# A change to a kernel

A Trainium2 kernel in Tile. Each change is traced through the code before it is run; then its result is given, and at the end why.

## The reference

~~~python
import numpy as np
import jax
import jax.numpy as jnp
def _softmax(x, axis=-1):
    return jax.nn.softmax(x, axis=axis)
def _gelu(x):
    return jax.nn.gelu(x, approximate=True)
def _silu(x):
    return jax.nn.silu(x)
def _sigmoid(x):
    return jax.nn.sigmoid(x)
def _layernorm(x, axis=-1, eps=1e-05):
    m = jnp.mean(x, axis=axis, keepdims=True)
    v = jnp.var(x, axis=axis, keepdims=True)
    return (x - m) / jnp.sqrt(v + eps)
def _scatter_add(tgt, idx, src, axis=0):
    return tgt.at[idx].add(src)
def _segment_sum(src, seg, n):
    return jax.ops.segment_sum(src, seg, n)
kernel_name = 'mk_gnn_resnorm_d2_gnn_r16_efde8f'
def setup_inputs(seed: int=0):
    np.random.seed(seed)
    _w = jnp.asarray
    def _rec_inputs():
        import jax
        import jax.numpy as jnp
        _gk = jax.random.key(seed)
        x = -6.415e-05 + 1 * jax.random.normal(jax.random.fold_in(_gk, 1), (625, 1024), jnp.float32)
        src = jax.random.randint(jax.random.fold_in(_gk, 2), (20000,), 0, 625, jnp.int32)
        dst = jax.random.randint(jax.random.fold_in(_gk, 3), (20000,), 0, 625, jnp.int32)
        _o = jnp.argsort(dst, stable=True)
        src = src[_o]
        dst = dst[_o]
        edge_type_8 = jax.random.randint(jax.random.fold_in(_gk, 13), (20000,), 0, 8, jnp.int32)
        return (x, src, dst, edge_type_8)
    x, src, dst, edge_type_8 = _rec_inputs()
    def _L0_gnn_setup():
        import jax, jax.numpy as jnp
        import numpy as np
        NEG_SLOPE = 0.1
        EPS = 1e-05
        key = jax.random.key(seed)
        k1, k2, k3, k4, k5 = jax.random.split(key, 5)
        N, E, DIN, DOUT = (625, 10000, 1024, 1024)
        x = jax.random.normal(k1, (N, DIN), dtype=jnp.float32)
        W = jax.random.normal(k2, (DIN, DOUT), dtype=jnp.float32) * 0.02
        a = jax.random.normal(k3, (1, 2 * DOUT), dtype=jnp.float32) * 0.02
        src = jax.random.randint(k4, (E,), 0, N, dtype=jnp.int64)
        dst = jax.random.randint(k5, (E,), 0, N, dtype=jnp.int64)
        return {'x': x, 'W': W, 'a': a, 'src': src, 'dst': dst}
    _L0_gnn_all = _L0_gnn_setup()
    _L0_gnn_in = {k: v for k, v in _L0_gnn_all.items() if k in ('W', 'a')}
    del _L0_gnn_all
    def _L1_gnn_setup():
        import jax, jax.numpy as jnp
        import numpy as np
        N, D, R, E = (625, 1024, 8, 5000)
        def _rgcn(x, edge_index, edge_type, weight, root, bias):
            src, dst = (edge_index[0], edge_index[1])
            msgs = x[src]
            out = x @ root + bias
            n = x.shape[0]
            for r in range(weight.shape[0]):
                mask = (edge_type == r).astype(x.dtype)
                sums = jax.ops.segment_sum(msgs * mask[:, None], dst, num_segments=n)
                cnt = jax.ops.segment_sum(mask, dst, num_segments=n)
                mean = sums / jnp.maximum(cnt, 1.0)[:, None]
                out = out + mean @ weight[r]
            return out
        key = jax.random.key(seed)
        ks = jax.random.split(key, 8)
        s = 1.0 / np.sqrt(D)
        x = jax.random.normal(ks[0], (N, D), dtype=jnp.float32)
        edge_index = jax.random.randint(ks[1], (2, E), 0, N, dtype=jnp.int64)
        edge_type = jax.random.randint(ks[2], (E,), 0, R, dtype=jnp.int64)
        weight = jax.random.normal(ks[3], (R, D, D), dtype=jnp.float32) * s
        root = jax.random.normal(ks[4], (D, D), dtype=jnp.float32) * s
        bias = jnp.zeros((D,), dtype=jnp.float32)
        w_gate = jax.random.normal(ks[5], (2 * D, D), dtype=jnp.float32) * (1.0 / np.sqrt(2 * D))
        b_gate = jnp.zeros((D,), dtype=jnp.float32)
        return {'x': x, 'edge_index': edge_index, 'edge_type': edge_type, 'weight': weight, 'root': root, 'bias': bias, 'w_gate': w_gate, 'b_gate': b_gate}
    _L1_gnn_all = _L1_gnn_setup()
    _L1_gnn_in = {k: v for k, v in _L1_gnn_all.items() if k in ('weight', 'root', 'bias', 'w_gate', 'b_gate')}
    del _L1_gnn_all
    return {'x': x, 'src': src, 'dst': dst, 'edge_type_8': edge_type_8, 'L0_gnn_W': _L0_gnn_in['W'], 'L0_gnn_a': _L0_gnn_in['a'], 'L1_gnn_weight': _L1_gnn_in['weight'], 'L1_gnn_root': _L1_gnn_in['root'], 'L1_gnn_bias': _L1_gnn_in['bias'], 'L1_gnn_w_gate': _L1_gnn_in['w_gate'], 'L1_gnn_b_gate': _L1_gnn_in['b_gate']}
def reference(x, src, dst, edge_type_8, L0_gnn_W, L0_gnn_a, L1_gnn_weight, L1_gnn_root, L1_gnn_bias, L1_gnn_w_gate, L1_gnn_b_gate):
    import jax
    import jax.numpy as jnp
    def _L0_gnn_ref(x, W, a, src, dst):
        import jax, jax.numpy as jnp
        import numpy as np
        NEG_SLOPE = 0.1
        EPS = 1e-05
        N = x.shape[0]
        d = W.shape[1]
        h = x @ W
        a_l, a_r = (a[0, :d], a[0, d:])
        al = h @ a_l
        ar = h @ a_r
        e = jnp.exp(-jax.nn.leaky_relu(al[src] + ar[dst], negative_slope=NEG_SLOPE))
        rowsum = jax.ops.segment_sum(e, src, num_segments=N)
        h_prime = jax.ops.segment_sum(e[:, None] * h[dst], src, num_segments=N)
        h_prime = h_prime / (rowsum[:, None] + EPS)
        return jax.nn.elu(h_prime)
    def _L1_gnn_ref(x, edge_index, edge_type, weight, root, bias, w_gate, b_gate):
        import jax, jax.numpy as jnp
        import numpy as np
        N, D, R, E = (625, 1024, 8, 5000)
        def _rgcn(x, edge_index, edge_type, weight, root, bias):
            src, dst = (edge_index[0], edge_index[1])
            msgs = x[src]
            out = x @ root + bias
            n = x.shape[0]
            for r in range(weight.shape[0]):
                mask = (edge_type == r).astype(x.dtype)
                sums = jax.ops.segment_sum(msgs * mask[:, None], dst, num_segments=n)
                cnt = jax.ops.segment_sum(mask, dst, num_segments=n)
                mean = sums / jnp.maximum(cnt, 1.0)[:, None]
                out = out + mean @ weight[r]
            return out
        u = _rgcn(x, edge_index, edge_type, weight, root, bias)
        z = jnp.concatenate([u, x], axis=1) @ w_gate + b_gate
        h = jnp.tanh(u) * z + x * (1.0 - z)
        return h
    edge_index = jnp.stack([src, dst])
    x = _layernorm(x + _L0_gnn_ref(x, L0_gnn_W, L0_gnn_a, src, dst), axis=-1)
    x = _layernorm(x + _L1_gnn_ref(x, edge_index, edge_type_8, L1_gnn_weight, L1_gnn_root, L1_gnn_bias, L1_gnn_w_gate, L1_gnn_b_gate), axis=-1)
    return x
_drawn_inputs = setup_inputs
def setup_inputs(seed=0):
    import zlib
    import numpy as np
    out = dict(_drawn_inputs(seed))
    spreads = {'L1_gnn_bias': (0.0, 0.1), 'L1_gnn_b_gate': (0.0, 0.1)}
    factors = {}
    for name, (base, spread) in spreads.items():
        noise = np.random.default_rng([zlib.crc32(name.encode()), seed]).standard_normal(out[name].shape)
        drawn = base * np.exp(spread * noise) if base else spread * noise
        out[name] = jnp.asarray(drawn.astype(out[name].dtype))
    for name, factor in factors.items():
        out[name] = (out[name] * factor).astype(out[name].dtype)
    return out
~~~

## The kernel

This version passes the check below. Parts that the changes do not touch are left out, as marked.

~~~python
import math
from contextlib import ExitStack
import concourse.bass as bass
import concourse.tile as tile
from concourse import mybir
from concourse.bass import ds
from concourse.masks import make_identity
from concourse._compat import with_exitstack
F32 = mybir.dt.float32
F16 = mybir.dt.float16
BF16 = mybir.dt.bfloat16
I32 = mybir.dt.int32
I16 = mybir.dt.int16
AF = mybir.ActivationFunctionType
OP = mybir.AluOpType
AX = mybir.AxisListType
N, D, R, E = 625, 1024, 8, 20000
P = 125
NT = N // P
KC = D // 128
HALF = D // 2
# ... lines 22 to 25 left out
EPS = 1e-5
# ... lines 27 to 44 left out
):
    nc = tc.nc
    const = ctx.enter_context(tc.tile_pool(name="const", bufs=1))
# ... lines 48 to 50 left out
    small = ctx.enter_context(tc.tile_pool(name="small", bufs=4))
    ps = ctx.enter_context(tc.tile_pool(name="ps", bufs=4, space=bass.MemoryType.PSUM))
    psw = ctx.enter_context(tc.tile_pool(name="psw", bufs=2, space=bass.MemoryType.PSUM))
    def bank(name):
        return ps.tile([128, 512], F32, tag="bank", name=name)
# ... lines 56 to 82 left out
    ident = const.tile([128, 128], F32, name="ident")
    make_identity(nc, ident)
    ones = const.tile([128, 128], F32, name="ones")
# ... lines 86 to 100 left out
    before = const.tile([128, 128], BF16, name="before")
# ... lines 102 to 118 left out
    with tc.tile_pool(name="ep", bufs=1) as ep, tc.tile_pool(name="eo", bufs=4) as eo:
# ... lines 120 to 124 left out
        nc.vector.tensor_scalar(st, srcf, float(P), None, op0=OP.is_ge)
# ... lines 126 to 174 left out
        nc.vector.tensor_tensor(slot3, run, base.unsqueeze(2).to_broadcast([P, NB, EC]), op=OP.add)
# ... lines 176 to 209 left out
    al = const.tile([P, NT], F32, name="al")
    ar = const.tile([P, NT], F32, name="ar")
    with tc.tile_pool(name="scores", bufs=2) as scores:
# ... lines 213 to 220 left out
    with tc.tile_pool(name="cp", bufs=4) as cp:
# ... lines 222 to 241 left out
    def layernorm(dst_t, src_t):
# ... lines 243 to 245 left out
        mv = small.tile([P, 2], F32, name="mv")
        nc.vector.bn_aggr(mv, stats.rearrange("p g s -> p (g s)"))
        rstd = small.tile([P, 1], F32, name="rstd")
# ... lines 249 to 251 left out
    with tc.tile_pool(name="l0", bufs=1) as l0:
# ... lines 253 to 256 left out
        ar_b = l0.tile([P, NT, P], F32, name="ar_b")
        nc.scalar.copy(ar_b, p_ar[:P, :NT * 128].rearrange("p (t n) -> p t n", t=NT)[:, :, :P])
        ar_b = ar_b.rearrange("p t n -> p (t n)")
        attT = l0.tile([P, NT, N], F32, name="attT")
        rsum = l0.tile([P, NT], F32, name="rsum")
        with tc.tile_pool(name="l0a", bufs=2) as l0w:
            for t in range(NT):
                c = l0w.tile([P, N], F32, name="c")
                nc.vector.tensor_reduce(
                    c, counts[:, t * R * N:(t + 1) * R * N].rearrange("p (r n) -> p n r", r=R),
                    axis=AX.X, op=OP.add)
# ... lines 268 to 275 left out
                for g, js in enumerate(((0, 1, 2), (3, 4))):
                    p = bank(f"patt_{t}_{g}")
                    for i, j in enumerate(js):
                        nc.tensor.transpose(p[:P, i * P:(i + 1) * P], att[:, j * P:(j + 1) * P], ident[:P, :P])
# ... lines 280 to 282 left out
        nc.vector.tensor_scalar(rinv, rsum, EPS, None, op0=OP.add)
        nc.vector.reciprocal(rinv, rinv)
        with tc.tile_pool(name="l0e", bufs=2) as l0w:
            for t in range(NT):
                for half in range(2):
                    cols = slice(half * HALF, (half + 1) * HALF)
                    p = bank(f"phh_{t}_{half}")
# ... lines 290 to 292 left out
                    v = l0w.tile([P, HALF], F32, name="v")
                    nc.vector.tensor_scalar(v, p[:P, :], rinv[:, t:t + 1], None, op0=OP.mult)
                    m = l0w.tile([P, HALF], F32, name="m")
# ... lines 296 to 303 left out
    bias_row = load_row(bias, "bias_row")
    u = nodes.tile([P, NT, D], F32, tag="h", name="u")
    for half in range(2):
        cols = slice(half * HALF, (half + 1) * HALF)
        w = load_w(root, half, f"root_{half}")
        for t in range(NT):
            p = bank(f"pr_{half}_{t}")
            product(p, lambda k: x1T[:, k, :], w, t)
            nc.vector.tensor_add(u[:, t, cols], p[:P, :], bias_row[:, cols])
    l1 = ctx.enter_context(tc.tile_pool(name="l1", bufs=1))
    for r in range(R):
        cf = [l1.tile([P, N], F32, tag="cf", name=f"cf_{r}_{t}", bufs=5) for t in range(NT)]
        for t in range(NT):
            nc.scalar.copy(cf[t], count(t, r))
        p = wide(f"pn_{r}")
        for c0, c1 in BANKS:
            for t in range(NT):
                nc.tensor.matmul(p[:, c0:c1], ones[:P, :], cf[t][:, c0:c1],
                                 start=(t == 0), stop=(t == NT - 1))
        inv = l1.tile([128, N], F32, tag="inv", name=f"inv_{r}")
        nc.vector.tensor_scalar(inv, p[:, :N], 1.0, None, op0=OP.max)
        nc.vector.reciprocal(inv, inv)
        mean = []
        for k in range(KC):
            p = wide(f"pm_{r}_{k}")
            for c0, c1 in BANKS:
                for t in range(NT):
                    nc.tensor.matmul(p[:, c0:c1], x_sb[:, t, k * 128:(k + 1) * 128], cf[t][:, c0:c1],
                                     start=(t == 0), stop=(t == NT - 1))
            m = l1.tile([128, N], F32, tag="mean", name=f"mean_{r}_{k}", bufs=8)
            nc.vector.tensor_tensor(m, p[:, :N], inv, op=OP.mult)
            mean.append(m)
        for half in range(2):
            cols = slice(half * HALF, (half + 1) * HALF)
            w = load_w(weight[r], half, f"w_{r}_{half}")
            for t in range(NT):
                p = bank(f"pu_{r}_{half}_{t}")
# ... lines 341 to 344 left out
    for k in range(KC):
        p = wide(f"puT_{k}")
        for t in range(NT):
            nc.tensor.transpose(p[:, t * 128:t * 128 + P], u[:, t, k * 128:(k + 1) * 128], ident[:P, :P])
        nc.scalar.copy(uT[k].rearrange("q (t n) -> q t n", t=NT),
                       p[:, :NT * 128].rearrange("q (t n) -> q t n", t=NT)[:, :, :P])
    for half in range(2):
        cols = slice(half * HALF, (half + 1) * HALF)
        wx = load_w(w_gate[D:, :], half, f"wgx_{half}")
        wu = load_w(w_gate[:D, :], half, f"wgu_{half}")
        for t in range(NT):
            p = bank(f"pz_{half}_{t}")
            product(p, lambda k: x1T[:, k, :], wx, t, stop=False)
            product(p, lambda k: uT[k], wu, t, start=False)
            z = l1.tile([P, HALF], F32, tag="z", name=f"z_{half}_{t}", bufs=2)
# ... lines 360 to 369 left out
ST = 5
TN = N // ST
SP = ST * 128
BLOCK = 32
NBLOCK = E // BLOCK
GCOLS = 12
NG = -(-TN // GCOLS)
NGS = ST * NG
TR = ST * R
LO = 128
ONE = TN + 1
# ... lines 381 to 386 left out
EPS12 = 2.0 ** -12
# ... lines 388 to 390 left out
def windows(nd):
    def most(d):
        return E / N * d + 4.5 * math.sqrt(E / N * d)
    def least(d):
        return E / N * d - 4.5 * math.sqrt(E / N * d)
    wins = []
    for j in range(math.ceil((most(nd) + BLOCK) / 128)):
        first = max(d for d in range(nd) if d == 0 or most(d) <= 128 * j - BLOCK)
        end = min([d for d in range(1, nd) if least(d) >= 128 * (j + 1)] + [nd])
        wins.append((first, end))
    return wins
def cols_of(g):
    return min(GCOLS, TN - g * GCOLS)
# ... lines 404 to 407 left out
def rows_of(t):
    return TN
@with_exitstack
def gnn_kernel(
    ctx: ExitStack,
    tc: tile.TileContext,
    x: bass.AP,
    src: bass.AP,
    dst: bass.AP,
    etype: bass.AP,
    w0: bass.AP,
    a: bass.AP,
    weight: bass.AP,
    root: bass.AP,
    bias: bass.AP,
    w_gate: bass.AP,
    b_gate: bass.AP,
    out: bass.AP,
):
    nc = tc.nc
    top = ctx.enter_context(tc.tile_pool(name="top", bufs=1))
    astray = top.tile([1, 1], I32, name="astray")
    fast(tc, astray, x, src, dst, etype, w0, a, weight, root, bias, w_gate, b_gate, out)
    n_astray = nc.values_load(astray[0:1, 0:1], min_val=0, max_val=2 * E,
                              skip_runtime_bounds_check_because="a count of edges")
    with tc.If(n_astray > 0):
        general(tc, x, src, dst, etype, w0, a, weight, root, bias, w_gate, b_gate, out)
@with_exitstack
def fast(
    ctx: ExitStack,
    tc: tile.TileContext,
    astray: bass.AP,
    x: bass.AP,
    src: bass.AP,
    dst: bass.AP,
    etype: bass.AP,
    w0: bass.AP,
    a: bass.AP,
    weight: bass.AP,
    root: bass.AP,
    bias: bass.AP,
    w_gate: bass.AP,
    b_gate: bass.AP,
    out: bass.AP,
):
    nc = tc.nc
    const = ctx.enter_context(tc.tile_pool(name="f_const", bufs=1))
    const.tile([128, 112], F32, name="margin")
    small = ctx.enter_context(tc.tile_pool(name="f_small", bufs=4))
# ... lines 457 to 462 left out
    def bank(name, pool=None):
        if pool is None:
            pool = len(turns) % 8 // 6
            turns.append(name)
        return ps[pool].tile([128, 512], F32, tag="bank", name=name)
    def in_turn(ins):
        tc.keep_in_program_order(ins)
    def load_w0(wpool):
        chunks = []
        for k in range(KC):
            if k % 2:
                w = rawp.tile([128, 2, HALF], F32, tag="raw", name=f"w0_{k}").rearrange("p i c -> p (i c)")
# ... lines 475 to 477 left out
            chunks.append(w)
        return chunks
    def load_row(rows, ap, name):
        r = rows.tile([128, D], F32, name=name)
        nc.sync.dma_start(
            r, bass.AP(tensor=ap.tensor, offset=ap.offset, ap=[[0, 128], [1, D]])
        )
        return r
    ident = const.tile([128, 128], F32, name="ident")
    make_identity(nc, ident)
    ones = const.tile([128, 128], F32, name="ones")
    nc.vector.memset(ones, 1.0)
    half_t = const.tile([128, 1], F32, name="half_t")
    nc.vector.memset(half_t, -0.5)
    iota16 = const.tile([128, SP], F16, name="iota16")
    nc.gpsimd.iota(iota16, pattern=[[1, SP]], base=0, channel_multiplier=0,
# ... lines 494 to 497 left out
    nc.gpsimd.iota(thr.rearrange("p (t g) h -> p t g h", t=ST), pattern=[[TN, ST], [GCOLS, NG], [0, 2]], base=0,
# ... lines 499 to 506 left out
    nc.gpsimd.memset(pad, float(LO * TR * 1000))
    firsts = const.tile([128, 2, NGS, 2], F32, name="firsts")
    for b in range(2):
        for h in range(2):
            nc.gpsimd.iota(firsts[:, b, :, h].rearrange("p (t g) -> p t g", t=ST),
                           pattern=[[TR * TN, ST], [TR * GCOLS, NG]], base=TR * FIRSTS[2 * b + h],
                           channel_multiplier=0, allow_small_or_imprecise_dtypes=True)
    al = const.tile([128, ST], F32, name="al")
    ar = const.tile([128, ST], F32, name="ar")
    nc.vector.memset(al, 0.0)
    nc.vector.memset(ar, 0.0)
    rsum = const.tile([128, ST, ST], F32, name="rsum")
    src2 = const.tile([128, 2, NGS, 2, 2], F16, name="src2")
    key2 = const.tile([128, 2, NGS, 2, 2], F16, name="key2")
    passes = [(root, "root")] + [(weight[r], f"w{r}") for r in range(R)]
# ... lines 522 to 524 left out
    def fetch():
# ... lines 526 to 528 left out
        w = rawp.tile([128, 2, HALF], F32, tag="raw", name=f"raw_{name}")
        nc.sync.dma_start(w, mat[k * 128:(k + 2) * 128, h * HALF:(h + 1) * HALF].rearrange("(i p) c -> p i c", p=128))
# ... lines 531 to 535 left out
    cd = dram.tile([R, 128, ST, SP], F16, name="cd")
    packed = dram.tile([NBLOCK + 5, BLOCK], F32, name="packed")
    def tile_cols(t):
        return slice(t * TN, t * TN + rows_of(t))
# ... lines 540 to 544 left out
    def load_x(pool, t, name, bufs=None, eng=nc.sync, clear=False):
        xt = pool.tile([128, D], F32, tag="x", name=f"{name}_{t}", bufs=bufs)
        if t < ST - 1:
            eng.dma_start(xt, x[t * TN:t * TN + 128, :])
        else:
            if clear:
                nc.gpsimd.memset(xt[96:], 0.0)
            xr = x[t * TN:t * TN + rows_of(t), :]
            move_rows(rows_of(t), lambda rows: eng.dma_start(xt[rows], xr[rows]))
        return xt
    def transposed(src_t, n, name, put, pool=None):
        for g in range(2):
            p = bank(f"{name}_{g}", pool)
            for j in range(4):
                k = 4 * g + j
                nc.tensor.transpose(p[:, j * 128:j * 128 + n], src_t[:n, k * 128:(k + 1) * 128], ident[:n, :n])
            put(slice(4 * g, 4 * g + 4), p.rearrange("q (j n) -> q j n", j=4)[:, :, :n])
    banks_h = {}
    def gather_h(t, j):
        n, nj = rows_of(t), rows_of(j)
        for half in range(2):
            if j == 0:
                banks_h[t, half] = bank(f"phh_{t}_{half}", 1 if t == EARLY else 0)
            nc.tensor.matmul(banks_h[t, half][:n, :], attT[:nj, j, tile_cols(t)],
                             h_sb[:nj, j, half * HALF:(half + 1) * HALF],
                             start=(j == 0), stop=(j == ST - 1), skip_group_check=True)
    with tc.tile_pool(name="f_w", bufs=4, side="right") as wpool, \
            tc.tile_pool(name="f_hot", bufs=HOTS, side="right") as hot, \
            tc.tile_pool(name="f_xin", bufs=2) as xin, \
            tc.tile_pool(name="f_cj", bufs=2) as cjp, \
            tc.tile_pool(name="f_scores", bufs=1) as scores, \
            tc.tile_pool(name="f_att", bufs=1) as attp:
        free = attT.rearrange("p t n -> p (t n)")
        per = E // TN
        edge_rows = free[:TN, D:D + 3 * per].bitcast(I32).rearrange("p (i c) -> p i c", i=3)
        rest, pack, samples = (free[:TN, D + i * per:D + (i + 1) * per] for i in (3, 4, 5))
# ... lines 581 to 590 left out
        def x_turned(t):
            n = rows_of(t)
# ... lines 593 to 595 left out
            if t + 2 < ST:
                x_next.append(load_x(xin, t + 2, "x"))
# ... lines 598 to 600 left out
        less = scores.tile([TN, per // BLOCK, 2 * NGS], F16, name="less")
        nc.vector.tensor_tensor(
            less, samples.unsqueeze(2).to_broadcast([TN, per // BLOCK, 2 * NGS]),
            thr[:TN].rearrange("p g h -> p (g h)").unsqueeze(1).to_broadcast([TN, per // BLOCK, 2 * NGS]), op=OP.is_lt)
        nc.vector.tensor_scalar(rest, edge_rows[:, 0, :], 1.0 / TN, 0.5 / TN - 0.5, op0=OP.mult, op1=OP.add)
        nc.vector.tensor_scalar(rest, rest, MAGIC, MAGIC, op0=OP.add, op1=OP.subtract)
        nc.vector.scalar_tensor_tensor(pack, rest, float(LO * R - TN), edge_rows[:, 0, :], op0=OP.mult, op1=OP.add)
        nc.vector.scalar_tensor_tensor(pack, edge_rows[:, 1, :], float(LO * TR), pack, op0=OP.mult, op1=OP.add)
        nc.vector.scalar_tensor_tensor(pack, edge_rows[:, 2, :], float(LO), pack, op0=OP.mult, op1=OP.add)
        packed_rows = packed[1:NBLOCK + 1, :].rearrange("(p m) c -> p (m c)", p=TN)
        nc.gpsimd.dma_start(packed_rows, pack)
        xT_next = x_turned(0)
        def gather_edges():
            p = bank("p_count", 0)
            for m in range(per // BLOCK):
                nc.tensor.matmul(p[:2 * NGS, :1], less[:, m, :], ones16[:TN], start=m == 0, stop=False)
# ... lines 617 to 620 left out
            nc.vector.tensor_scalar(at_block, later[:2 * NGS], base, float(NBLOCK + 1), op0=OP.add, op1=OP.min)
            edges = scores.tile([2 * NGS, 2, 4, BLOCK], F32, name="edges")
            for b in range(2):
                nc.gpsimd.indirect_dma_start(edges[:, b].rearrange("p i c -> p (i c)"), None, packed[:, :],
                                             bass.IndirectOffsetOnAxis(ap=at_block[:, b, :1], axis=0))
            return edges
        def place_edges():
            pe = bank("p_edges", 0)[:, :4 * NGS]
            for b in range(2):
                nc.tensor.transpose(pe[:, b * 2 * NGS:(b + 1) * 2 * NGS], edges[:, b].rearrange("p i c -> p (i c)"),
                                    ident[:2 * NGS, :2 * NGS])
            q = scores.tile([128, 4 * NGS], F32, name="q")
            nc.vector.tensor_scalar(q, pe, 1.0 / LO, 0.5 / LO - 0.5, op0=OP.mult, op1=OP.add)
            nc.vector.tensor_scalar(q, q, MAGIC, MAGIC, op0=OP.add, op1=OP.subtract)
            def twice(ap):
                return ap.unsqueeze(2).to_broadcast([128, 4 * NGS, 2])
            nc.vector.tensor_tensor(key2.rearrange("p b g h w -> p (b g h) w"), twice(q),
                                    twice(firsts.rearrange("p b g h -> p (b g h)")), op=OP.subtract)
            nc.vector.scalar_tensor_tensor(src2.rearrange("p b g h w -> p (b g h) w"), twice(q), -float(LO), twice(pe),
                                           op0=OP.mult, op1=OP.add)
        ct, fours = [], []
# ... lines 642 to 644 left out
        def h_parts(t, xT):
            n = rows_of(t)
            halves_h = [bank(f"ph_{t}_{half}", 1) for half in range(2)]
            for k in range(KC):
                for half, p in enumerate(halves_h):
                    nc.tensor.matmul(p[:n, :], xT[:, k, :n], w0_sb[k][:, half * HALF:(half + 1) * HALF],
                                     start=k == 0, stop=k == KC - 1)
                if k == KC - 1:
                    for half, p in enumerate(halves_h):
                        nc.scalar.copy(h_sb[:n, t, half * HALF:(half + 1) * HALF], p[:n, :])
                yield
        def row_sums(t):
            n = rows_of(t)
            for col, row in ((al, al_row), (ar, ar_row)):
# ... lines 659 to 662 left out
        def one_hots(n):
# ... lines 664 to 666 left out
            def equal(made, v2, width):
                c = v2.shape[1]
                nc.vector.tensor_tensor(
                    made.rearrange("p c (j w) -> p c j w", w=2),
                    iota16[:, :width].rearrange("p (j w) -> p j w", w=2).unsqueeze(1).to_broadcast([128, c, width // 2, 2]),
                    v2.unsqueeze(2).to_broadcast([128, c, width // 2, 2]),
                    op=OP.is_equal)
            for b in range(-(-len(wins) // 2)):
                equal(s_hot[:, b, :i1 - i0, :, :ONE].rearrange("p g h c -> p (g h) c"),
                      src2[:, b, i0:i1].rearrange("p g h w -> p (g h) w"), ONE)
            at = 0
            for j, (first, end) in enumerate(wins):
                width = TR * (end - first)
                equal(m_hot[:, :i1 - i0, at:at + width], key2[:, j // 2, i0:i1, j % 2, :], width)
                at += width
            for i in range(i0, i1):
                built[i] = s_hot[:, :, i - i0], m_hot[:, i - i0], n
        def counts_of(i, cj):
            g = i % NG
            s_hot, m_hot, _ = built[i]
            p = bank(f"pc_{i}", 0)
            at = 0
            for j, (first, end) in enumerate(WINS[g]):
                nc.tensor.matmul(p[:, TR * first:TR * end], s_hot[:, j // 2, j % 2, :],
                                 m_hot[:, at:at + TR * (end - first)],
                                 start=j == 0, stop=j == len(WINS[g]) - 1, skip_group_check=True)
                at += TR * (WINS[0][j][1] - first)
            nd = cols_of(g)
            nc.scalar.copy(cj.rearrange("s t r d -> s (t r) d")[:, :, g * GCOLS:g * GCOLS + nd],
                           p[:, :TR * nd].rearrange("s (d q) -> s q d", q=TR))
        def all_types(j, part, put=lambda ins: None):
            n = rows_of(j)
            if part == 0:
                c4 = attp.tile([128, ST, 4, 128], F16, name="c4")[:, :, :, :n]
                fours.append(c4)
                put(nc.vector.tensor_tensor(c4, cjs[j][:, :, 0:4, :n], cjs[j][:, :, 4:8, :n], op=OP.add))
                return
            c4 = fours.pop()
            c2 = c4[:, :, 0:2, :]
            c1 = attp.tile([128, ST, 128], F16, name=f"c1_{j}")[:, :, :n]
            ct.append(c1)
# ... lines 708 to 723 stand in the diff
        def times_edges(j):
            in_turn(nc.vector.tensor_tensor(es[j], es[j], ct[j], op=OP.mult))
        def sum_scores(j):
            in_turn(nc.vector.tensor_reduce(rsum[:, :, j], es[j], axis=AX.X, op=OP.add))
        def turn_scores(j, e):
            n = rows_of(j)
            for t0, t1 in ((0, 3), (3, ST)):
                p = bank(f"patt_{j}_{t0}", 1)
                for t in range(t0, t1):
                    m = rows_of(t)
                    nc.tensor.transpose(p[:n, (t - t0) * TN:(t - t0) * TN + m], e[:m, t, :], ident[:m, :m])
                c0, c1 = t0 * TN, t1 * TN
                if j:
                    nc.scalar.copy(attT[:n, j, c0:c1], p[:n, :c1 - c0])
                else:
                    in_turn(nc.vector.tensor_copy(attT[:n, j, c0:c1], p[:n, :c1 - c0]))
        def store_counts(j, cj):
            for r in range(R):
                nc.sync.dma_start(cd[r][:, :, j * 128:(j + 1) * 128], cj[:, :, r, :])
        for k, _ in enumerate(h_parts(0, xT_next)):
# ... lines 744 to 749 left out
        es = []
# ... lines 751 to 761 left out
        n_steps = (ST - 1) * KC
        steps = 0
        def spread_ar():
            for t0, t1 in ((0, 3), (3, ST)):
                p = bank(f"p_ar_{t0}", 0)
                for t in range(t0, t1):
                    nc.tensor.transpose(p[:, (t - t0) * 128:(t - t0 + 1) * 128],
                                        ar[:, t:t + 1].to_broadcast([128, 128]), ident)
                nc.scalar.copy(ar_b[:, t0 * 128:t1 * 128], p[:, :(t1 - t0) * 128])
        def counted(j):
            if j < ST - 2:
                all_types(j, 0)
                all_types(j, 1)
# ... lines 775 to 783 stand in the diff
            scores_of(1, parts=(1,))
        for n in range(HOTS - 1):
            one_hots(n)
        for i in range(NGS):
            while steps < min(n_steps, (i + 1) * n_steps // H_GROUPS):
                next(h_steps, None)
                steps += 1
                if steps % KC == 0:
                    due.append((i + (LAG if steps < n_steps else 0), row_sums, steps // KC))
                    if steps == n_steps:
                        due.append((i + 6, first_scores, None))
            if i % NG == 0:
                cj = cjp.tile([128, ST, R, 128], F16, tag="cj", name=f"cj_{i // NG}")
                nc.gpsimd.memset(cj[:, :, :, TN:], 0.0)
                cjs.append(cj)
# ... lines 799 to 802 left out
            if i % NG == NG - 1:
                due.append((i + LAG, counted, i // NG))
# ... lines 805 to 808 left out
        for _, do, arg in due:
            do(arg)
        for _ in range(4):
            fetch()
        turn_scores(0, es[0])
        for j in range(ST):
            gather_h(0, j)
            sum_scores(j)
            if j + 1 < ST:
                later_types = j + 3 if j < 2 else None
                if later_types:
                    all_types(later_types, 0, in_turn)
                times_edges(j + 1)
                if later_types:
                    all_types(later_types, 1, in_turn)
                if j + 2 < ST:
                    scores_of(j + 2)
                turn_scores(j + 1, es[j + 1])
            for t in range(1, EARLY):
                gather_h(t, j)
    rinv = const.tile([128, ST], F32, name="rinv")
    nc.vector.tensor_reduce(rinv, rsum, axis=AX.X, op=OP.add)
    nc.vector.tensor_scalar(rinv, rinv, EPS, None, op0=OP.add)
    nc.vector.reciprocal(rinv, rinv)
    rneg = const.tile([128, ST], F32, name="rneg")
    nc.vector.tensor_scalar(rneg, rinv, -1.0, None, op0=OP.mult)
    def rstd_of(stats, n):
# ... lines 836 to 842 stand in the diff
    xp = ctx.enter_context(tc.tile_pool(name="f_x1", bufs=1, side="right"))
    def prepare(count, pinned=False):
        for _ in range(count):
            if not fetched:
                return
            w, i, name = fetched.pop(0)
            g, m, e = (up.tile([128, HALF], F32R, tag=tag, name=f"{tag}_{name}_{i}") for tag in ("g", "m", "e"))
            w = w[:, i, :]
            nc.scalar.activation(g, w, AF.Copy, scale=DOWN)
            nc.scalar.activation(e, w, AF.Copy, scale=UP12 * DOWN)
            rest = nc.vector.scalar_tensor_tensor(m, w, UP12, e.bitcast(F32), op0=OP.mult, op1=OP.subtract)
            if pinned:
                in_turn(rest)
            nc.vector.tensor_tensor(e, g.bitcast(F32), m.bitcast(F32), op=OP.subtract)
            ready.append((g, m, e))
# ... lines 858 to 860 left out
    def pieces_of(h, l, d, ks, p):
        nc.scalar.activation(h[:, ks, :], p, AF.Copy, scale=DOWN)
        nc.vector.tensor_tensor(l[:, ks, :], p, h[:, ks, :].bitcast(F32), op=OP.subtract)
# ... lines 864 to 868 left out
    def dense_tiles(ts, chunks, name, by_chunk):
        sums = {t: (bank(f"p1_{name}_{t}"), bank(f"p2_{name}_{t}")) for t in ts}
        def first(t, k, g, m):
            h, l, _ = x1[t]
            nc.tensor.matmul(sums[t][0], h[:, k, :], g, start=k == 0, stop=False, skip_group_check=True)
            nc.tensor.matmul(sums[t][0], l[:, k, :], m, start=False, stop=k == KC - 1, skip_group_check=True)
        def second(t, k, e):
            nc.tensor.matmul(sums[t][1], x1[t][2][:, k, :], e, start=k == 0, stop=k == KC - 1, skip_group_check=True)
        for k, (g, m, e) in enumerate(chunks):
            for t in ts:
                first(t, k, g, m)
                if by_chunk:
                    second(t, k, e)
        if not by_chunk:
            for k, (g, m, e) in enumerate(chunks):
                for t in ts:
                    second(t, k, e)
        return sums
    def dense(name, put, after=None, goes_on=False):
        chunks = [ready.pop(0) for _ in range(KC)]
        steps = [(t,) for t in range(ST - 2)] + ([(ST - 2, ST - 1)] if goes_on else [(ST - 2,), (ST - 1,)])
        for ts in steps:
            for t, (p1, p2) in dense_tiles(ts, chunks, name, ts[0] == 0 or len(ts) > 1).items():
                n = rows_of(t)
                put(t, p1[:n, :], p2[:n, :])
                if t == 1:
                    prepare(UNITS - KC)
                if after:
                    after(t)
        prepare(2 * KC - UNITS)
    x1d = dram.tile([N, D], F32, name="x1d")
    elus = ExitStack()
    elu = elus.enter_context(tc.tile_pool(name="f_elu", bufs=2, side="right"))
    def attend(t):
        n = rows_of(t)
        x_t = load_x(elu, t, "x1", bufs=ST, clear=True)
        for half in range(2):
            cols = slice(half * HALF, (half + 1) * HALF)
            p = banks_h.pop((t, half))
            m = elu.tile([128, HALF], F32, name="m")
            q = elu.tile([128, HALF], F32, name="q")
            nc.scalar.activation(m[:n], p[:n, :], AF.Relu, scale=rneg[:n, t:t + 1])
            nc.scalar.activation(m[:n], m[:n], AF.Exp, scale=-1.0)
# ... lines 912 to 923 stand in the diff
    def start_rows(pool, row, tags):
        made = []
        for t in range(ST):
            parts = [pool.tile([128, HALF], F32, tag=tags[h] + f"_{t}", name=f"{row.name}_{tags[h]}_{t}") for h in range(2)]
            for h, part in enumerate(parts):
                nc.sync.dma_start(part, bass.AP(tensor=row.tensor, offset=row.offset + h * HALF, ap=[[0, 128], [1, HALF]]))
            made.append(parts)
        return made
    prepare(KC, pinned=True)
    for j in range(ST):
        gather_h(EARLY, j)
    done = [attend(0)]
    turned_pieces(done[0], 0, "x1")
    for j in range(ST):
# ... lines 938 to 944 stand in the diff
            turned_pieces(done[1], 1, "x1")
    def add_to(acc, h):
        def put(t, p1, p2):
            at = acc[t][h][:rows_of(t)]
# ... lines 949 to 960 stand in the diff
    aggp = agg.enter_context(tc.tile_pool(name="f_agg", bufs=1, side="right"))
# ... lines 962 to 983 stand in the diff
        nc.sync.dma_start(c, cd[r])
        cs.append(c)
    def cast_counts(r):
        c16 = cs.pop(0)
        c = aggp.tile([128, ST, SP], F32R, tag="cf", name=f"cf_{r}")
        for t in range(ST):
            nc.scalar.copy(c[:, t, :], c16[:, t, :])
# ... lines 991 to 999 stand in the diff
            def put(t, p1, p2):
                n = rows_of(t)
                v = l1p.tile([128, HALF], F32, tag="v", name="v", bufs=2)
                nc.scalar.activation(v[:n], p1, AF.Copy, scale=1.0 + EPS12)
                nc.vector.scalar_tensor_tensor(v[:n], p2, -EPS12, v[:n], op0=OP.mult, op1=OP.add)
                hi, lo = (yp.tile([128, HALF], F32R, tag=f"y{i}_{t}", name=f"y{i}_{t}") for i in range(2))
                nc.scalar.copy(hi[:n], v[:n])
# ... lines 1007 to 1012 stand in the diff
                n = rows_of(j)
                if t0 == 0:
                    banks_u[j] = bank(f"pu_{r}_{h}_{j}")
                p = banks_u[j]
                for t in range(t0, t1):
                    m = rows_of(t)
                    for i, piece in enumerate(y[t]):
                        nc.tensor.matmul(p, c[:m, t, j * 128:(j + 1) * 128], piece[:m], start=(t == 0 and i == 0),
                                         stop=(t == ST - 1 and i == 1), skip_group_check=True)
# ... lines 1022 to 1027 stand in the diff
                part(j, ST - 1, ST)
            for j in range(2, ST):
                part(j, 0, ST)
        cf.pop(0)
        if r + 1 < R:
            cast_counts(r + 1)
    agg.close()
    z = start_rows(yp, b_gate, ("y0", "y1"))
    gp = ctx.enter_context(tc.tile_pool(name="f_gate", bufs=1))
    stats = gp.tile([128, ST, 2, 6], F32, name="stats_z")
    def turn_u(t):
        n = rows_of(t)
        h, l, d = x1[t] = [xp.tile([128, KC, 128], F32R, tag=f"{i}_{t}", name=f"u_{i}_{t}") for i in "hld"]
        for half in range(2):
            p = bank(f"pu_{t}_{half}")
            for j in range(4):
                nc.tensor.transpose(p[:, j * 128:(j + 1) * 128], u[t][half][:, j * 128:(j + 1) * 128], ident)
# ... lines 1045 to 1048 left out
    def x1_rows(t, h):
        n = rows_of(t)
        v = gp.tile([128, HALF], F32, tag="xr", name=f"xr_{t}_{h}", bufs=4)
        move_rows(n, lambda rows: nc.sync.dma_start(v[rows], x1d[t * TN + rows.start:t * TN + rows.stop,
                                                                 h * HALF:(h + 1) * HALF]))
        return v
    def mix(h):
        def put(t, p1, p2):
            n = rows_of(t)
            xr = x1_rows(t, h)
            th = u[t][h][:n]
            nc.gpsimd.tensor_tensor(th, th, xr[:n], op=OP.subtract)
            at = z[t][h][:n]
            if (t, h) == (ST - 1, 1):
                nc.vector.scalar_tensor_tensor(at, p1, 1.0 + EPS12, at, op0=OP.mult, op1=OP.add)
                nc.vector.tensor_tensor(at, at, th, op=OP.mult)
                nc.vector.scalar_tensor_tensor(at, xr[:n], 2.0, at, op0=OP.mult, op1=OP.add)
                nc.scalar.activation(th, th, AF.Copy, scale=-EPS12)
                nc.vector.tensor_tensor(th, p2, th, op=OP.mult)
                nc.vector.tensor_tensor(at, at, th, op=OP.add)
            else:
                add_to(z, h)(t, p1, p2)
                nc.vector.tensor_tensor(at, at, th, op=OP.mult)
                nc.vector.scalar_tensor_tensor(at, xr[:n], 2.0, at, op0=OP.mult, op1=OP.add)
            nc.vector.bn_stats(stats[:n, t, h, :], at)
            if h == 1:
                mv, rstd = rstd_of(stats[:, t], n)
                if t < ST - 1:
                    shift = small.tile([128, 1], F32, name="shift")
                    nc.gpsimd.tensor_tensor(shift[:n], mv[:n, 0:1], rstd[:n], op=OP.mult)
                    nc.gpsimd.tensor_scalar(shift[:n], shift[:n], -1.0, None, op0=OP.mult)
                for half in range(2):
                    at = z[t][half][:n]
                    if t < ST - 1:
                        nc.scalar.activation(at, at, AF.Identity, scale=rstd[:n], bias=shift[:n])
                    else:
                        nc.vector.tensor_scalar(at, at, mv[:n, 0:1], rstd[:n], op0=OP.subtract, op1=OP.mult)
                    rows_out = out[t * TN:t * TN + n, half * HALF:(half + 1) * HALF]
                    move_rows(n, lambda rows: nc.sync.dma_start(rows_out[rows], at[rows]))
        return put
    dense("wgx0", add_to(z, 0), goes_on=True)
    dense("wgx1", add_to(z, 1), after=lambda t: t < ST - 2 and turn_u(t), goes_on=True)
    dense("wgu0", mix(0), after=lambda t: t < 2 and turn_u(t + ST - 2), goes_on=True)
    dense("wgu1", mix(1))
# ... lines 1093 to 1095 left out
def kernel(**inputs):
# ... lines 1097 to 1103 left out
    for name in _INS:
        a = _np.ascontiguousarray(inputs[name])
        arrays[f"in_{name}_dram"] = a
        args.append(nc.dram_tensor(f"in_{name}_dram", a.shape, _mybir.dt.from_np(a.dtype), kind="ExternalInput").ap())
    for i, (shape, dtype) in enumerate(_OUTS):
        dt = _mybir.dt.from_np(_np.dtype(dtype))
        args.append(nc.dram_tensor(f"out_{i}_dram", shape, dt, kind="ExternalOutput").ap())
# ... lines 1111 to 1115 left out
~~~

## The check

Each version is built for the chip and then run in the instruction-level simulator with its race detector on. The run must end, and the outputs must be finite and agree with the reference within bounds. A version can fail by a data race, a semaphore race, a deadlock, NaN or inf, wrong values, a read of memory that it has not written, or a refusal by the build. The simulator fills memory that was never written with NaN and refuses most reads of bytes that still belong to an earlier tile. Tile gives a tile its slot at its first write; tiles of one tag take their slots in the order in which the code first writes them, while other ready work may be reordered; a deadlock over slots is found when the kernel is built.

## Change 1, to the kernel above

~~~diff
--- before.py
+++ after.py
@@ -708,16 +708,15 @@
             put(nc.vector.tensor_tensor(c2, c2, c4[:, :, 2:4, :], op=OP.add))
             put(nc.vector.tensor_tensor(c1, c2[:, :, 0, :], c2[:, :, 1, :], op=OP.add))
         ar_b = attp.tile([128, SP], F32, name="ar_b")
-        def sums_of(j, eng):
+        def scores_of(j, parts=(0, 1)):
             n = rows_of(j)
-            e = attp.tile([128, ST, 128], F32, name=f"e_{j}")[:, :, :n]
-            i = eng.tensor_tensor(e, ar_b[:, j * 128:j * 128 + n].unsqueeze(1).to_broadcast([128, ST, n]),
-                                  al.unsqueeze(2).to_broadcast([128, ST, n]), op=OP.add)
-            es.append(e)
-            return i
-        def scores_of(j, parts=(0, 1)):
             if 0 in parts:
-                in_turn(nc.vector.scalar_tensor_tensor(es[j], ct[j], 1.0, es[j], op0=OP.min, op1=OP.mult))
+                e = attp.tile([128, ST, 128], F32, name=f"e_{j}")[:, :, :n]
+                es.append(e)
+                in_turn(nc.vector.tensor_tensor(
+                    e, ar_b[:, j * 128:j * 128 + n].unsqueeze(1).to_broadcast([128, ST, n]),
+                    al.unsqueeze(2).to_broadcast([128, ST, n]), op=OP.add))
+                in_turn(nc.vector.scalar_tensor_tensor(e, ct[j], 1.0, e, op0=OP.min, op1=OP.mult))
             if 1 in parts:
                 in_turn(nc.vector.scalar_tensor_tensor(es[j], es[j], SLOPE, es[j], op0=OP.mult, op1=OP.max))
                 nc.scalar.activation(es[j], es[j], AF.Exp, scale=-1.0)
@@ -775,9 +774,6 @@
             store_counts(j, cjs[j])
         def first_scores(_):
             spread_ar()
-            in_turn(sums_of(0, nc.vector))
-            for j in range(1, ST):
-                sums_of(j, nc.gpsimd)
             scores_of(0)
             scores_of(1, parts=(0,))
             times_edges(0)
@@ -836,7 +832,7 @@
         mv = small.tile([128, 2], F32, name="mv")
         nc.vector.bn_aggr(mv[:n], stats[:n].rearrange("p g s -> p (g s)"))
         rstd = small.tile([128, 1], F32, name="rstd")
-        nc.gpsimd.tensor_scalar(rstd[:n], mv[:n, 1:2], EPS, None, op0=OP.add)
+        nc.vector.tensor_scalar(rstd[:n], mv[:n, 1:2], EPS, None, op0=OP.add)
         nc.gpsimd.tensor_tensor(rstd[:n], rstd[:n], half_t[:n], op=OP.pow)
         return mv, rstd
     up = ctx.enter_context(tc.tile_pool(name="f_units", bufs=UNITS, side="right"))
@@ -912,12 +908,15 @@
             nc.scalar.activation(q[:n], p[:n, :], AF.Relu, scale=rinv[:n, t:t + 1])
             v = x_t[:n, cols]
             nc.vector.scalar_tensor_tensor(v, m[:n], -1.0, v, op0=OP.add, op1=OP.add)
-            (nc.gpsimd if t else nc.vector).tensor_tensor(v, q[:n], v, op=OP.add)
+            nc.vector.tensor_tensor(v, q[:n], v, op=OP.add)
         stats = small.tile([128, 2, 6], F32, name="stats")
         for g in range(2):
             nc.vector.bn_stats(stats[:n, g, :], x_t[:n, g * HALF:(g + 1) * HALF])
         mv, rstd = rstd_of(stats, n)
-        nc.vector.tensor_scalar(x_t[:n], x_t[:n], mv[:n, 0:1], rstd[:n], op0=OP.subtract, op1=OP.mult)
+        shift = small.tile([128, 1], F32, name="shift")
+        nc.vector.tensor_scalar(shift[:n], mv[:n, 0:1], -1.0, None, op0=OP.mult)
+        nc.scalar.activation(shift[:n], shift[:n], AF.Copy, scale=rstd[:n])
+        nc.scalar.activation(x_t[:n], x_t[:n], AF.Identity, scale=rstd[:n], bias=shift[:n])
         rows_out = x1d[t * TN:t * TN + n, :]
         move_rows(n, lambda rows: nc.sync.dma_start(rows_out[rows], x_t[rows]))
         return x_t
@@ -938,7 +937,7 @@
         gather_h(EARLY + 1, j)
     stage.close()
     l1p = ctx.enter_context(tc.tile_pool(name="f_l1", bufs=1))
-    u = start_rows(l1p, bias, ("u0", "u1"))
+    u = [[l1p.tile([128, HALF], F32, tag=f"u{h}_{t}", name=f"u{h}_{t}") for h in range(2)] for t in range(ST)]
     for t in (1, 2):
         done.append(attend(t))
         if t == 1:
@@ -949,12 +948,18 @@
             nc.vector.scalar_tensor_tensor(at, p1, 1.0 + EPS12, at, op0=OP.mult, op1=OP.add)
             nc.vector.scalar_tensor_tensor(at, p2, -EPS12, at, op0=OP.mult, op1=OP.add)
         return put
+    def start_u(h):
+        def put(t, p1, p2):
+            at = u[t][h][:rows_of(t)]
+            nc.scalar.activation(at, p1, AF.Copy, scale=1.0 + EPS12)
+            nc.vector.scalar_tensor_tensor(at, p2, -EPS12, at, op0=OP.mult, op1=OP.add)
+        return put
     def later_x1(t):
         if t + 2 < ST:
             if t + 3 < ST:
                 done.append(attend(t + 3))
             turned_pieces(done[t + 2], t + 2, "x1")
-    dense("root0", add_to(u, 0), after=later_x1, goes_on=True)
+    dense("root0", start_u(0), after=later_x1, goes_on=True)
     elus.close()
     yp = ctx.enter_context(tc.tile_pool(name="f_y", bufs=1))
     agg = ExitStack()
@@ -962,22 +967,26 @@
     inv = yp.tile([128, ST, R], F32, name="inv")
     nc.vector.memset(inv, 1.0)
     ins16 = aggp.tile([128, ST, SP], F16, tag="cs", name="ins16")[:R]
-    ins = aggp.tile([128, ST, SP], F32, tag="cf", name="ins")[:R, 0, :]
     nc.sync.dma_start(ins16, cd[:, ONE, :, :])
-    nc.gpsimd.tensor_tensor(ins, ins16[:, 0, :], ins16[:, 1, :], op=OP.add)
-    for t in range(2, ST):
-        nc.gpsimd.tensor_tensor(ins, ins16[:, t, :], ins, op=OP.add)
-    p = bank("p_ins")
-    for t in range(ST):
-        n = rows_of(t)
-        nc.tensor.transpose(p[:n, t * R:(t + 1) * R], ins[:, t * 128:t * 128 + n], ident[:R, :R])
-        nc.vector.tensor_scalar(inv[:n, t, :], p[:n, t * R:(t + 1) * R], 1.0, None, op0=OP.max)
-    nc.vector.reciprocal(inv, inv)
-    in_r = small.tile([R, 1], F32, name="in_r")
-    nc.vector.tensor_reduce(in_r, ins, axis=AX.X, op=OP.add)
-    p = bank("p_all")
-    nc.tensor.matmul(p[:1, :1], in_r, ones[:R, :1], start=True, stop=True)
-    nc.vector.tensor_scalar(astray, p[:1, :1], -1.0, float(E), op0=OP.mult, op1=OP.add)
+    ins = iota16[:R]
+    ident16 = src2.rearrange("p b g h w -> p (b g h w)")[:R, :R]
+    def add_ins():
+        nc.vector.tensor_copy(ident16, ident[:R, :R])
+        nc.vector.tensor_tensor(ins, ins16[:, 0, :], ins16[:, 1, :], op=OP.add)
+        for t in range(2, ST):
+            nc.vector.tensor_tensor(ins, ins16[:, t, :], ins, op=OP.add)
+    def use_ins():
+        p = bank("p_ins")
+        for t in range(ST):
+            nc.tensor.matmul(p[:TN, t * R:(t + 1) * R], ins[:, t * 128:t * 128 + TN], ident16, start=True, stop=True)
+        p = p[:TN, :ST * R]
+        nc.vector.tensor_scalar(inv[:TN].rearrange("p t r -> p (t r)"), p, 1.0, None, op0=OP.max)
+        nc.vector.reciprocal(inv, inv)
+        in_p = small.tile([TN, 1], F32, name="in_p")
+        nc.vector.tensor_reduce(in_p, p, axis=AX.X, op=OP.add)
+        p = bank("p_all")
+        nc.tensor.matmul(p[:1, :1], in_p, ones[:TN, :1], start=True, stop=True)
+        nc.vector.tensor_scalar(astray, p[:1, :1], -1.0, float(E), op0=OP.mult, op1=OP.add)
     cs, cf = [], []
     def load_counts(r):
         c = aggp.tile([128, ST, SP], F16, tag="cs", name=f"cs_{r}")
@@ -991,9 +1000,10 @@
         cf.append(c)
         if r + 1 < R:
             load_counts(r + 1)
+    dense("root1", start_u(1), goes_on=True)
+    add_ins()
     load_counts(0)
     cast_counts(0)
-    dense("root1", add_to(u, 1), goes_on=True)
     for r in range(R):
         for h in range(2):
             y = {}
@@ -1007,6 +1017,8 @@
                 nc.vector.tensor_tensor(lo[:n], v[:n], hi[:n].bitcast(F32), op=OP.subtract)
                 y[t] = hi, lo
             dense(f"w{r}_{h}", put)
+            if (r, h) == (0, 0):
+                use_ins()
             c = cf[0]
             banks_u = {}
             def part(j, t0, t1):
@@ -1022,6 +1034,12 @@
                 if t1 == ST:
                     at = u[j][h][:n]
                     nc.vector.scalar_tensor_tensor(at, p[:n], inv[:n, j, r:r + 1], at, op0=OP.mult, op1=OP.add)
+                    if r == 1:
+                        nc.vector.tensor_tensor(at, at, bias_row[:n], op=OP.add)
+            if r == 1:
+                bias_row = l1p.tile([128, HALF], F32, tag="v", name=f"bias_{h}", bufs=2)
+                nc.sync.dma_start(bias_row, bass.AP(tensor=bias.tensor, offset=bias.offset + h * HALF,
+                                                    ap=[[0, 128], [1, HALF]]))
             for j in range(2):
                 part(j, 0, ST - 1)
             for j in range(2):
~~~

### Trace

1. Hunks in order.
 - `sums_of` is folded into `scores_of`: tiles `e_{j}` of `attp`, list `es`, the add over `ar_b` and `al` now on VectorE under `in_turn`.
 - `first_scores` loses the `sums_of` calls, four of them on GpSimd.
 - `rstd_of`: the EPS add moves to VectorE.
 - `attend`: the add of `q` is always on VectorE; the normalise becomes `shift` [128,1] in `small` plus ScalarE Copy and Identity.
 - `u`: ten [128,512] tiles of `l1p`, tags `u{h}_{t}`, with no DMA of the bias rows.
 - `start_u` is added; `root0` and `root1` use it.
 - `ins` becomes `iota16[:R]` and `ident16` a view of `src2`; `add_ins` and `use_ins` do in-degree work by matmul; tag `cf` loses its `ins` tile.
 - `root1` moves before `load_counts(0)`; `use_ins` runs after `dense("w0_0")`.
 - For r == 1, `bias_row` (tag `v` of `l1p`) is loaded and added to `u`.

2. `es` indexing. Does every `es[j]` exist when used? `first_scores` calls `scores_of(0)`, which appends es[0], then `scores_of(1, parts=(0,))`, which appends es[1], then `times_edges(0)`; later `scores_of(1, parts=(1,))` uses es[1]. In the final loop j=0 runs `times_edges(1)`, `scores_of(2)` (appends es[2]) and `turn_scores(1, es[1])`. At j=1 `times_edges(2)` uses es[2] and `scores_of(3)` appends es[3]. At j=2, `scores_of(4)` appends es[4]; j=3 uses `times_edges(4)`. Index and list length agree throughout.

3. `ct` in those calls. ct[3] is made by `all_types(3, ...)` at j=0, before `scores_of(3)` at j=1; ct[4] is made at j=1, before j=2. `e` is [128,5,125], and both broadcasts have that shape. `ar_b` is written by `spread_ar()`, still called first. `al` is cleared over 128 partitions by `nc.vector.memset(al, 0.0)`. No unwritten row enters here.

4. `in_turn` on the new add. Could the VectorE order close a cycle? The add needs `ar_b` (ScalarE copies of PE transposes) and `al`, both issued earlier in the text; nothing they need stands behind the add. The chain only points backwards.

5. `rstd_of` on VectorE reads and writes SBUF [125,1]; GpSimd then takes the power. Tile places the cross-engine wait. Values are the same.

6. `attend`. `shift` = -mean on VectorE, then times rstd on ScalarE, then `x*rstd + shift`, which equals (x-mean)*rstd. ScalarE accepts per-partition scale and bias operands, as the Trainium skill's ScalarE page states. The same Identity form stands in `mix`. Tag `shift` in `small` has four slots, each consumed within the same `attend`. Arithmetic holds.

7. In-degrees. `ins16[:, t, :]` is [8,640] F16, and the sum goes into `iota16[:8]`. Is `iota16` still wanted? Its printed readers are the one-hots, which precede. The values are edge counts per node and type, about 4, exact in F16. `ident16` takes the first 8 of 440 elements of `src2`, and `tensor_copy` writes all 8×8. Each matmul has K=8, output [125,8] F32 at columns 8t to 8t+7, 40 columns in one bank; each is its own start and stop group, so cleared bits lose nothing. `inv[:TN]` viewed as [125,40] is in t, r order, matching p. `in_p` is the row sum and the ones matmul totals it; `astray` is E minus that. `use_ins` comes before the first `part` of r=0, h=0, so `inv` is ready in time.

8. `cs` slot: `ins16` is read by `add_ins()` before `load_counts(0)` writes the next `cs` tile. First writes follow that text order, so a one-slot tag is safe. `cf` simply has one tile fewer.

9. Bias. `part` for r=1 adds `bias_row[:n]` when t1 == ST, which is once per (h, j): j=0,1 in the second loop, j=2..4 in the third. `bias_row` is bound before any `part` call of r=1, and its DMA fills 128 rows of 512. Tag `v` has two slots; the v tiles of the preceding dense are consumed inside their `put`, so a slot frees without needing `bias_row` gone. The sum is the same up to rounding.

10. `u`. Who writes its bytes now? Before, `start_rows` filled each `part` with a DMA whose source is `ap=[[0, 128], [1, HALF]]`, that is, all 128 partitions. After, the first writer is `start_u`: `at = u[t][h][:rows_of(t)]`. `rows_of` returns TN = 625 // 5 = 125. So `nc.scalar.activation(at, p1, ...)` writes partitions 0 to 124, for t=0, t=2 and t=4 alike. The `part` update uses `[:n]`, and the bias add uses `[:n]`. Partitions 125, 126 and 127 of all ten tiles have no printed writer.

11. Does anything read them? `turn_u` has `nc.tensor.transpose(p[:, j * 128:(j + 1) * 128], u[t][half][:, j * 128:(j + 1) * 128], ident)`. The input slice has no row bound and the identity is the full 128×128, so K = 128 and partitions 125 to 127 are read. By contrast, `transposed` bounds its source with `src_t[:n]` and `ident[:n, :n]`, and `piece[:m]` bounds the y reads. The unbounded form depended on the bias DMA.

12. Could an unseen line fill them? The lines hidden inside `turn_u` stand after the printed transposes in its loop, and the diff's `u` line creates tiles without a clear. Between creation and `dense("wgx1", ..., after=... turn_u(t))`, the only printed writes to `u` are those of step 10. `turn_u(0)` is the first such read.

13. What lies in those bytes? `f_l1` is opened straight after `stage.close()`, so its addresses probably reuse SBUF released by earlier tiles; three partitions may then still carry earlier tiles' ownership. Where an address was fresh, it holds NaN. PE transpose being a matmul against the identity, NaN times zero could also spread over the bank, but the illegal read is met first.

14. `mix`: `th = u[t][h][:n]`, bounded. `z` still comes from `start_rows`, full 128 rows. Only the `turn_u` read is uncovered.

15. Weighing: the score reordering, the matmul in-degrees and the late bias hold. The dropped bias DMA was also the sole writer of rows 125 to 127 of `u`, and `turn_u` reads them on every schedule. The expected failure is a refused read of unwritten or earlier-tile bytes at the first `turn_u`; NaN is the nearest alternative.

Verdict before the run: it reads memory that it has not written, or goes out of bounds (chance of passing: 5 in 100).

### Result

The version produced NaN or inf.

~~~text
NonfiniteError: pu_0_0_6799 has 1536 nan elements, 2.34375%
~~~

## Trying a fix

Steps 10 and 11 found this. `pu_0_0_6799` is the bank of `turn_u(0)`, half 0. Input rows 125 to 127 become three columns of each 128-column block: 3 × 4 × 128 = 1536 of 65536 elements, the message's 2.34375%. The rows held NaN, and nothing was refused.

~~~diff
--- before.py
+++ after.py
@@ -939,4 +939,7 @@
     l1p = ctx.enter_context(tc.tile_pool(name="f_l1", bufs=1))
     u = [[l1p.tile([128, HALF], F32, tag=f"u{h}_{t}", name=f"u{h}_{t}") for h in range(2)] for t in range(ST)]
+    for parts in u:
+        for part_u in parts:
+            nc.gpsimd.memset(part_u[96:], 0.0)
     for t in (1, 2):
         done.append(attend(t))
~~~

The memset covers partitions 96 to 127 of all ten tiles. `start_u` later overwrites 96 to 124, ordered by Tile, so zeros remain in 125 to 127 and every transpose input is finite. Full bank writes stay, which likely suits the left-out reads of `p`. No space is added. The risks are ten GpSimd writes that wait for released memory, and a second fault in the new in-degree or bias code; both look small. Chance of passing: 87 in 100.

The patched version passed the check.

The patched version passed, so the NaN had no source beyond what the memset fills, and no second fault showed; it was not run on a chip. This cures the unwritten read and keeps the late bias. If those rows reach only output rows that are dropped, as seems likely from the printed lines, the zeros change no result on a chip. It gives up little: ten extra GpSimd writes, of which partitions 96 to 124 are written again by `start_u`. Bounding the transpose by `[:n]` and `ident[:n, :n]` is another place, untested; the forecast's word on the reads of `p` guesses at left-out lines.

## Why change 1 failed

The deciding rule is the check's: memory that was never written holds NaN, and a transpose reads every partition that its input slice names. Before the change, `u = start_rows(l1p, bias, ("u0", "u1"))` protected these lines, since its DMA wrote whole tiles.

On a chip (not run) the three rows would be stale bytes. They become columns 125 to 127 of the stationary operand, hence output rows that `p1[:n, :]` drops in the gate, so likely only the checker objects; the lines after the transposes are left out.

The trace in hindsight. The verdict was right about the cause, the `u` rows without a writer, but not about the form that step 15 expected: a refused read. NaN, its nearest alternative, came. Steps 10 and 11 decided it.

Step 13 has a false clause: "the illegal read is met first". No refusal came. Its "NaN times zero could also spread over the bank" did not happen: the count of NaN elements is exactly that of three columns in each block. Its reuse of `f_l1` addresses was a guess. Step 12's doubt about unseen writers is settled for `u[0][0]`: none made its three rows finite.

To carry over. When a full-height load that initialises a tile is replaced by a compute write over `[:n]`, look for later reads without a row bound, such as a transpose with the full identity, and see who writes the remaining partitions.
